# A change to a kernel

A Trainium2 kernel in raw Bass. Each change is traced through the code before it is run; then its result is given, and at the end why.

## The inputs

From the reference program:

~~~python
kernel_name = 'mk_macaron_d1_jaxref_r4_37a46c'
_drawn_inputs = setup_inputs
def setup_inputs(seed: int=0):
    np.random.seed(seed)
    _w = jnp.asarray
    def _L0_attn_setup():
        import jax, jax.numpy as jnp
        import numpy as np
        H = 16
        def _split_heads(t):
            B, N, D = t.shape
            return t.reshape(B, N, H, D // H).transpose(0, 2, 1, 3)
        key = jax.random.key(seed)
        ks = jax.random.split(key, 9)
        B, N, D = (4, 1024, 256)
        mk = lambda k, shape: jax.random.normal(k, shape, dtype=jnp.float32) * 0.02
        return {'x': jax.random.normal(ks[0], (B, N, D), dtype=jnp.float32), 'Wq': mk(ks[1], (D, D)), 'bq': mk(ks[2], (D,)), 'Wk': mk(ks[3], (D, D)), 'bk': mk(ks[4], (D,)), 'Wv': mk(ks[5], (D, D)), 'bv': mk(ks[6], (D,)), 'Wo': mk(ks[7], (D, D)), 'bo': mk(ks[8], (D,))}
    _L0_attn_in = _L0_attn_setup()
    def _L0_ffn_setup():
        import jax, jax.numpy as jnp
        import numpy as np
        E = 8
        K = 2
        CF = 1.25
        key = jax.random.key(seed)
        kx, kr, kg, ku, kd = jax.random.split(key, 5)
        D, F = (256, 1024)
        x = jax.random.normal(kx, (4, 512, D), dtype=jnp.float32)
        router_w = 0.02 * jax.random.normal(kr, (E, D), dtype=jnp.float32)
        wg = jax.random.normal(kg, (E, D, F), dtype=jnp.float32) / np.sqrt(D)
        wu = jax.random.normal(ku, (E, D, F), dtype=jnp.float32) / np.sqrt(D)
        wd = jax.random.normal(kd, (E, F, D), dtype=jnp.float32) / np.sqrt(F)
        return {'x': x, 'router_w': router_w, 'wg': wg, 'wu': wu, 'wd': wd}
    _L0_ffn_in = _L0_ffn_setup()
    _d = {'L0_attn_x': _L0_attn_in['x'], 'L0_attn_Wq': _L0_attn_in['Wq'], 'L0_attn_bq': _L0_attn_in['bq'], 'L0_attn_Wk': _L0_attn_in['Wk'], 'L0_attn_bk': _L0_attn_in['bk'], 'L0_attn_Wv': _L0_attn_in['Wv'], 'L0_attn_bv': _L0_attn_in['bv'], 'L0_attn_Wo': _L0_attn_in['Wo'], 'L0_attn_bo': _L0_attn_in['bo'], 'L0_ffn_router_w': _L0_ffn_in['router_w'], 'L0_ffn_wg': _L0_ffn_in['wg'], 'L0_ffn_wu': _L0_ffn_in['wu'], 'L0_ffn_wd': _L0_ffn_in['wd']}
    _x0 = _d['L0_attn_x']
    _d['L0_attn_x'] = jax.random.normal(jax.random.fold_in(jax.random.key(seed), 1), (4, 2048, 256), dtype=_x0.dtype)
    del _x0
    return _d
def setup_inputs(seed=0):
    import zlib
    import numpy as np
    out = dict(_drawn_inputs(seed))
    spreads = {}
    factors = {'L0_attn_Wq': 26.057,
     'L0_attn_bq': 200.0,
     'L0_attn_Wv': 8.0,
     'L0_attn_bv': 5.917,
     'L0_attn_Wo': 6.276}
    for name, (base, spread) in spreads.items():
        noise = np.random.default_rng([zlib.crc32(name.encode()), seed]).standard_normal(out[name].shape)
        drawn = base * np.exp(spread * noise) if base else spread * noise
        out[name] = jnp.asarray(drawn.astype(out[name].dtype))
    for name, factor in factors.items():
        out[name] = (out[name] * factor).astype(out[name].dtype)
    return out
~~~

## The kernel

This version passes the check below. Parts that the changes do not touch are left out, as marked.

~~~python
import concourse.bass as bass
from concourse import mybir
from contextlib import ExitStack
from collections import namedtuple
def macaron_block(nc, x, wq, bq, wv, bv, wo, bo, router_w, wg, wu, wd, out):
    f32, f16, b16, i32, u32, i16 = (mybir.dt.float32, mybir.dt.float16, mybir.dt.bfloat16,
                               mybir.dt.int32, mybir.dt.uint32, mybir.dt.int16)
    ALU, ACT, AX = mybir.AluOpType, mybir.ActivationFunctionType, mybir.AxisListType
    add, sub, mult = ALU.add, ALU.subtract, ALU.mult
    P = 128
    B, SEQ, D = x.shape
    N = B * SEQ
    E, _, F = wg.shape
    C = int(1.25 * N / E)
    NT = N // P
# ... lines 16 to 45 left out
    ROUNDS = 5
# ... lines 47 to 60 left out
    with ctx:
# ... lines 62 to 65 left out
        bank = [ctx.enter_context(nc.psum_tensor(f"bank{i}", [P, 512], f32)) for i in range(8)]
# ... lines 67 to 96 left out
        cuts_at = sb("cuts_at", [P, ROUNDS, RADIX], f32)
# ... lines 98 to 106 left out
        t1 = sb("t1", [P, NT, E], f32)
# ... lines 108 to 112 left out
        wS = sb("wS", [P, 4 * P], f32)
# ... lines 114 to 137 left out
        v4 = sb("v4", [P, NT], f32)
# ... lines 139 to 160 left out
        ties = t1[:, :, :].rearrange("p t e -> p (t e)")
# ... lines 162 to 205 left out
        def ffn_sems(p):
            names = ("loaded kept stat_ready rstd_ready xn_ready hi_ready lo_ready turned turned_ok cent_ready "
                     "logit_ready logit_out dstep ex_ready w_ready route_turned masked signed parts_ready counted cuts_ready ranked "
# ... lines 209 to 213 left out
            scaled = "ab".index(p)
            only_first = ("loaded", "amax_ready", "amax_all")
            return namedtuple("FfnSems", names + ["first", "scaled"])(
                *(None if scaled and n in only_first else sem(f"{n}_{p}") for n in names), first, scaled)
        class Chain:
            def __init__(self, eng, sm):
                self.eng, self.sm, self.base, self.n = eng, sm, 0, 0
            def mark(self, ins):
                self.n += 1
                return ins.then_inc(self.sm, 1)
            def wait(self):
                self.eng.wait_ge(self.sm, self.base + self.n)
            def step(self, ins):
                self.mark(ins)
                self.wait()
# ... lines 229 to 237 left out
        at_names = ("x_in stat rstd xn hi lo q cent ex qs qhi qlo ekhi eklo gt gt_out "
# ... lines 239 to 274 left out
        def bc(ap, axis, n):
            ap = ap.unsqueeze(axis)
            shape = list(ap.shape)
            shape[axis] = n
            return ap.to_broadcast(shape)
# ... lines 280 to 282 left out
            a, z = CHUNKS[u // FT]
            return (z - a) * P
        def wait_for(eng, sm, n):
            if not (isinstance(n, int) and n <= 0):
                eng.wait_ge(sm, n)
        def tiles(ap, t, n):
            return ap[:, t:t + n] if isinstance(t, int) else ap[:, bass.ds(t, n)]
        def two_moments(v, r, pair, t):
            two = tiles(xs, t + 2 * pair, 2).rearrange("p t d -> p d t")
            return v.bn_stats(moments[:, r, 2 * pair:2 * pair + 2, :].rearrange("p g s -> p (g s)"), two)
        def variance_of(v, r, part=slice(0, G4)):
            return v.tensor_scalar(rstd[:, r, part], moments[:, r, part, 2], XSCALE ** -2 / D, EPS * XSCALE ** -2, mult, add)
        def batches(eng, body):
            body(-1, range(QUADS))
            body(0, range(QUADS))
            with eng.Fori(0, B - 2) as i:
                body(i + 1, range(QUADS))
            body(B - 1, range(QUADS - 1))
        def quad(b, j):
            b, j = b + j // QUADS, j % QUADS
            return None if isinstance(b, int) and not 0 <= b < B else (b, j)
        def quads(b, j):
            s = j + 1
            return [quad(b, s + n) for n in (3, 2, 1, 0, -1, -1 - QUADS)]
        def nothing(n):
            pass
        def route_part(ap, h):
            return ap[:, 0:PAIR * FIRST] if h == 0 else ap[:, PAIR * FIRST:NT]
        def in_batches(b):
            return not isinstance(b, int) or 0 <= b < B
        at_rows = [rows[:, j] for j in range(RING)]
        at_xt = [xt2[:, :, :, :, :].rearrange("p h t c n -> p (h t) c n"),
                 wgu[1][:, :, :, :].rearrange("p a k f -> p (a k f)")[:, 0:G4 * 2 * D].rearrange(
                     "p (t c n) -> p t c n", t=G4, c=2 * KD)]
        def turned_by(q):
            b, j = q
            return 16 * (QUADS // 2 * b + j // 2 + 1)
        def made(n):
            return n + 1 if not isinstance(n, int) or n > 0 else n
        def opens(b, j):
            return isinstance(b, int) and b == 0 and j == 0
        HALVED = (slice(0, G4 // 2), slice(G4 // 2, G4))
        xt2_flat = xt2[:, :, :, :, :].rearrange("p h t c n -> p h (t c n)")
        FIRST = STEPS - 2
        TURN_BANK = (0, 3)
        SPLIT_FROM = 2
        AMAX_AT = {9: (0,), 14: (1,), 15: (2, 3), 16: (4, 5), 17: (6,), 18: (7, 8), 19: (9, 10), 20: (11,)}
        AMAX_JOIN = 21
# ... lines 331 to 336 stand in the diff
        def _(pool):
            gs = Chain(pool, s_gstep)
            gs.mark(pool.memset(ident[:, :], 0.0))
            gs.step(pool.memset(ident16[:, :], 0.0))
            for m in (ident, ident16):
                gs.mark(pool.affine_select(out=m[:, :], in_=m[:, :], compare_op=ALU.not_equal, fill=1.0, base=0,
                                           pattern=[[-1, P]], channel_multiplier=1))
            for S in sems:
                for sm, n in ((S.turned_ok, 2), (S.lo_ready, 2), (S.logit_out, 1),
                              (S.s_ready, 2), (S.h32_ready, 2), (S.h_ready, HB), (S.d_out, 2), (S.d_ready, 1),
                              (S.piece_used, 2)):
                    pool.sem_inc(sm, n)
            pool.sem_inc(at.x2, 2)
            small = dict(allow_small_or_imprecise_dtypes=True)
            gs.mark(pool.iota(edesc[:, :], [[-1, E]], base=E, channel_multiplier=0, **small))
            gs.step(pool.memset(mhalf[:, :], -0.5))
            gs.mark(pool.iota(slot_a[:, :], [[1, P]], base=0, channel_multiplier=0, **small))
            gs.mark(pool.iota(slot_b[:, :], [[P, ST]], base=P, channel_multiplier=0, **small))
            gs.mark(pool.iota(val[:, :, 0], [[1, NT]], base=1, channel_multiplier=0, **small))
            gs.mark(pool.iota(val[:, :, 1], [[0, NT]], base=0, channel_multiplier=1, **small))
            gs.mark(pool.memset(ones_sq[:, :], 1.0))
            for r in range(ROUNDS):
                gs.mark(pool.iota(cuts_at[:, r, 0:CUTS], [[RADIX ** (ROUNDS - 1 - r), CUTS]],
                                  base=RADIX ** (ROUNDS - 1 - r), channel_multiplier=0, **small))
            gs.step(pool.memset(cuts_at[:, :, CUTS:], 0.0))
            gs.mark(pool.tensor_scalar(cuts_at[:, :, BY_DVE:CUTS], cuts_at[:, :, BY_DVE:CUTS], 0.5, None, sub))
            pool.wait_ge(s_boot, 2)
            for k in range(CUTS):
                gs.mark(pool.tensor_scalar(enough[:, k, :], sel8[:, :], float(C) - (0 if k < BY_DVE else N / 2) - NEVER,
                                           NEVER, mult, add))
            for m, weight in enumerate((1.0, -0.5)):
                gs.mark(pool.tensor_scalar(sel16[:, m, :], sel8[:, :], weight, None, mult))
# ... lines 369 to 374 stand in the diff
                pool.tensor_tensor(hot_v[:, r], bc(hot_b[:, r], 2, 2), bc(val[:, at, :], 3, ST), mult).then_inc(S.hot_v_ready, 1)
            def gather(S, n, units=None):
                pool.wait_ge(S.ids_ready, n + 1)
                settle(pool)
                for j, blocks in enumerate(PARTS):
                    for s in blocks:
                        if units is not None:
                            pool.wait_ge(S.u_ready, units + READ_AT + 1 + s // 2)
                            settle(pool)
                        pool.indirect_dma_start(
                            out=gat_w[:, s, :], out_offset=None, in_=rows_d,
                            in_offset=bass.IndirectOffsetOnAxis(ap=id_next[:, s:s + 1], axis=0),
                            bounds_check=N - 1).then_inc(gathered[j], 16)
            def expert(S, e, dst, last):
                if not last:
                    for i in range(LP):
                        list_piece(S, e + 1, i)
                    gather(S, e + 1, UNITS * e)
                for s in range(ST):
                    pool.wait_ge(S.d_out, ST * e + s + 1 + 2)
                    settle(pool)
                    pool.indirect_dma_start(
                        out=dst, out_offset=bass.IndirectOffsetOnAxis(ap=id_cur[:, s:s + 1], axis=0),
                        in_=stage[:, s, :], in_offset=None, bounds_check=N - 1, compute_op=add).then_inc(S.added, 16)
                pool.wait_ge(S.added, 16 * ST * e + 16 * ST)
                pool.sem_inc(S.landed, 1)
            def ffn(S, dst, head, beside):
                def power(q, r):
                    pool.wait_ge(S.stat_ready, q + 1)
                    pool.tensor_tensor(rstd[:, r, :], rstd[:, r, :], mhalf[:, :], ALU.pow).then_inc(S.rstd_ready, 1)
                def low(q, r):
                    pool.wait_ge(S.hi_ready, q + 1)
                    j = q % RING
                    pool.tensor_tensor(rows[:, j, :, D:2 * D], xn[:, r, :, :], rows[:, j, :, 0:D],
                                       sub).then_inc(S.lo_ready, 1)
                def step(i, beside):
                    power(2 * i + 1, 1)
                    low(2 * i, 0)
                    beside(2 * i)
                    power(2 * i + 2, 0)
                    low(2 * i + 1, 1)
                    beside(2 * i + 1)
                power(0, 0)
                beside(-1)
                for i in range(head):
                    step(i, beside)
                for i in range(head, STEPS - 1):
                    step(i, nothing)
# ... lines 423 to 428 stand in the diff
                pool.wait_ge(S.kept, 16 * (1 if S is sems[0] else B * QUADS))
                pool.sem_inc(S.landed, 1)
                with pool.Fori(0, E - 1) as e:
                    expert(S, e, dst, False)
                expert(S, E - 1, dst, True)
            def power(b, j):
                q, r = QUADS * b + j, j % 2
                for n, part in enumerate(HALVED) if opens(b, j) else ((made(q + 1) - 1, slice(0, G4)),):
                    pool.wait_ge(at.stat, n + 1)
                    pool.tensor_tensor(rstd[:, r, part], rstd[:, r, part], mhalf[:, part], ALU.pow).then_inc(at.rstd, 1)
                    pool.wait_ge(at.rstd, 2 * n + 1)
                    pool.tensor_tensor(nmean[:, r, part], nmean[:, r, part], rstd[:, r, part], mult).then_inc(at.rstd, 1)
            def norm_low(b, j, halves=(0, 1)):
                q = QUADS * b + j
                for n, part in [(n, HALVED[n]) for n in halves] if opens(b, j) else ((made(q + 1) - 1, slice(0, G4)),):
                    pool.wait_ge(at.hi, n + 1)
                    pool.tensor_tensor(at_rows[j][:, part, D:2 * D], xn[:, j % 2, part, :], at_rows[j][:, part, 0:D],
                                       sub).then_inc(at.lo, 1)
            def queries_low(b, j):
                pool.wait_ge(at.qhi, QUADS * b + j + 1)
                pool.tensor_tensor(qrow[:, j % 2, :, D:2 * D], qb[:, j % 2], qrow[:, j % 2, :, 0:D],
                                   sub).then_inc(at.qlo, 1)
            def keys_low(b, j):
                pool.wait_ge(at.ekhi, QUADS * b + j + 1)
                pool.tensor_tensor(ekrow[:, j % 2, :, D:2 * D], ekb[:, j % 2], ekrow[:, j % 2, :, 0:D],
                                   sub).then_inc(at.eklo, 1)
            def body(b, steps):
                for j in steps:
                    far, ahead, _, now, _, _ = quads(b, j)
                    if ahead and opens(*ahead):
                        norm_low(*ahead, (0,))
                        power(*far)
                        norm_low(*ahead, (1,))
                    elif ahead:
                        norm_low(*ahead)
                    if far and not (ahead and opens(*ahead)):
                        power(*far)
                    if now:
                        keys_low(*now)
                        queries_low(*now)
            ffn(sems[0], x1_d, 0, nothing)
            batches(pool, body)
            ffn(sems[1], of, 4, nothing)
        @block.sync
        def _(sp):
            sp.dma_start(rw8[:, :], router_w).then_inc(s_rwld, 16)
            sp.dma_start(wq32[:, :, :], wq.rearrange("(k p) d -> p k d", p=P)).then_inc(s_rwld, 16)
            sp.dma_start(bq32[:, :], bq.unsqueeze(0).to_broadcast([2, D])).then_inc(s_rwld, 16)
# ... lines 477 to 519 left out
            def turn_rows(S, n, units=None):
                for j, blocks in enumerate(PARTS):
# ... lines 522 to 536 left out
                    if units is not None and not S.scaled and j in (1, 2):
# ... lines 538 to 606 left out
            batches(sp, body)
            last = (B - 1) * QUADS
            turn_q(B - 1, QUADS - 1)
            keep(last - 2)
            keep(last - 1)
            for i in range(3):
                store_rows(sems[1], i)
            keep(last)
            keep(last + 1)
            store_rows(sems[1], 3)
            keep(last + 2)
            store_rows(sems[1], 4)
            keep(last + 3)
            for i in range(5, STEPS):
                store_rows(sems[1], i)
            sp.wait_ge(at.out, 2 * B * QUADS)
            first_raw(sems[1])
            experts(sems[1])
        @block.scalar
        def _(act):
            def split_hi(m, h, done):
                r, hi, _ = halves(m, h)
                act.activation(hi, r, ACT.Copy, scale=sc_next[:, m:m + 1] if m < 2 else sc_cur[:, 2:3]).then_inc(done, 1)
            def ffn_in(S, head, beside):
                def high(i, r):
                    q = 2 * i + r
                    j = q % RING
                    if q >= RING:
                        act.wait_ge(rows_stored[j], stored(S, j, q // RING))
                    elif S is sems[1]:
                        act.wait_ge(at.gt, (B - 1) * QUADS + j + 1)
                    act.wait_ge(S.xn_ready, q + 1)
                    act.activation(rows[:, j, :, 0:D], xn[:, r, :, :], ACT.Copy).then_inc(S.hi_ready, 1)
                def turned(q):
                    for k in range(2):
                        act.wait_ge(S.turned, 2 * q + k + 1)
                        wait_for(act, S.logit_ready, 2 * q + k - 1)
                        act.activation(xt2_flat[:, k, :], bank16[TURN_BANK[k]], ACT.Copy).then_inc(S.turned_ok, 1)
                def logits_out(i):
                    act.wait_ge(S.logit_ready, 4 * i + 4)
                    act.activation(col(lg, PAIR * i, PAIR).rearrange("p t e -> p (t e)"), bank[2][:, 0:PAIR * E], ACT.Copy,
                                   scale=rws[:, 6:7]).then_inc(S.logit_out, 1)
                def step(i, beside):
                    high(i, 0)
                    turned(2 * i - 1)
                    beside(2 * i)
                    high(i, 1)
                    logits_out(i - 1)
# ... lines 655 to 661 stand in the diff
                high(0, 1)
                beside(0)
                turned(0)
                beside(1)
                for i in range(1, 1 + head):
                    step(i, beside)
                for i in range(1 + head, STEPS - 1):
                    step(i, nothing)
                high(STEPS - 1, 0)
                turned(2 * STEPS - 3)
                high(STEPS - 1, 1)
                logits_out(STEPS - 2)
                exponentials(0)
                turned(2 * STEPS - 2)
# ... lines 676 to 681 stand in the diff
                        act.activation(masks[:, k, :], key, ACT.Sign, scale=-1.0, bias=cand[:, k:k + 1]).then_inc(S.signed, 1)
                    act.wait_ge(S.counted, 2 * r + 1)
                    act.activation(parts[:, :], bank[4][:, 0:CUTS * E], ACT.Copy).then_inc(S.parts_ready, 1)
            def unit_silu(S, e, u):
                act.wait_ge(S.g_ready, UNITS * e + u + 1)
                act.wait_ge(S.h32_ready, UNITS * e + u + 1)
                w = wide(u)
                act.activation(act_s[:, u % 2, 0:w], bank[u % 2][:, 0:w], ACT.Silu,
                               scale=sc_cur[:, 3:4]).then_inc(S.s_ready, 1)
            def unit_hi(S, e, u):
                c, f = divmod(u, FT)
                act.wait_ge(S.h32_ready, UNITS * e + u + 1 + 2)
                act.activation(hid[:, 0, f, SPAN[c]], h32[:, u % HB, 0:wide(u)], ACT.Copy).then_inc(S.hhi_ready, 1)
            def expert(S, e, last):
                act.wait_ge(S.cur_ready, e + 1)
                for u in range(UNITS):
                    unit_silu(S, e, u)
                    if u:
                        unit_hi(S, e, u - 1)
                    if u in DOWN_HI_AT:
                        h = DOWN_HI_AT.index(u)
                        if h == 0:
                            act.wait_ge(S.raw_d, 16 * e + 16)
                            act.wait_ge(S.d_ready, ST * e + 1)
                        split_hi(2, h, S.d_hi)
                unit_hi(S, e, UNITS - 1)
                for s in range(ST):
                    act.wait_ge(S.d_ready, ST * e + s + 1 + 1)
                    if s == 0:
                        act.wait_ge(S.landed, e + 1)
                        act.wait_ge(S.wfac_ready, e + 1)
                    act.activation(stage[:, s, :], bank[4 + s % 2][:, 0:D], ACT.Copy,
                                   scale=w_fac[:, s:s + 1]).then_inc(S.d_out, 1)
                    k = s - SPLIT_FROM
                    if not last and 0 <= k < 4:
                        if k == 0:
                            act.wait_ge(S.scales_ready, e + 2)
                        if k < 2:
                            act.wait_ge((S.raw_g, S.raw_u)[k], 16 * e + 32)
                        split_hi(k % 2, k // 2, S.gu_hi)
            def ffn(S, head, beside):
                if S is sems[0]:
                    act.wait_ge(s_boot, 6)
                    act.activation(rwh[:, 0, :], rw8[:, :], ACT.Copy, scale=rws[0:E, 0:1]).then_inc(s_boota, 1)
                else:
                    act.wait_ge(at.q, 2 * B * QUADS)
                ffn_in(S, head, beside)
                act.wait_ge(S.scales_ready, 1)
# ... lines 730 to 736 left out
                for s in range(BY_PE):
                    act.wait_ge(S.counted, 4 * ROUNDS + s + 1)
                    act.activation(xT[:, :, s * P:(s + 1) * P], bank16[s][:, 0:2 * KD * P].rearrange("p (c t) -> p c t", t=P),
                                   ACT.Copy).then_inc(turned[0], 16)
# ... lines 741 to 744 left out
            def norm_x(b, j):
                q, r = QUADS * b + j, j % 2
                for n, part in enumerate(HALVED) if opens(b, j) else ((made(q + 1) - 1, slice(0, G4)),):
# ... lines 748 to 753 left out
                    if opens(b, j):
                        act.wait_ge(at.xn, n + 1)
                        act.activation(at_rows[j][:, part, 0:D], xn[:, r, part, :], ACT.Copy).then_inc(at.hi, 1)
            def norm_hi(b, j):
# ... lines 758 to 762 left out
                act.activation(at_rows[j][:, :, 0:D], xn[:, r, :, :], ACT.Copy).then_inc(at.hi, 1)
            def queries_exp(b, j):
                act.wait_ge(at.cent, QUADS * b + j + 1)
                act.activation(qb[:, j % 2], qb[:, j % 2], ACT.Exp, scale=rws[:, 7:8]).then_inc(at.ex, 1)
# ... lines 767 to 773 left out
            def queries_hi(b, j):
# ... lines 775 to 777 left out
                act.activation(qrow[:, r, :, 0:D], qb[:, r], ACT.Copy).then_inc(at.qhi, 1)
            def m2_hi(m):
                act.wait_ge(at.m_scale, m + 1)
                act.activation(m2h[:, 0], m2f, ACT.Copy, scale=mx2[:, 2:3]).then_inc(at.m_hi, 1)
            def products_out(m):
                act.wait_ge(at.gt, QUADS * (m + 1))
                act.activation(gt_s, bank[4][:, :].rearrange("p (k d) -> p k d", k=KD), ACT.Copy,
# ... lines 785 to 810 left out
            act.activation(wq16[:, 0, :, :], wq32[:, :, :], ACT.Copy, scale=rws[:, 1:2])
            act.activation(bq_part[:, 0], bq32[:, :], ACT.Copy, scale=rws[0:2, 1:2]).then_inc(s_boota, 1)
# ... lines 813 to 815 left out
        def _(dve):
# ... lines 817 to 819 left out
            bs.step(dve.tensor_copy(same_e[:, :].rearrange("p (t e) -> p t e", e=E), bc(sel8[:, :], 1, TC)))
# ... lines 821 to 842 left out
            def attention_constants():
# ... lines 844 to 853 left out
                bs.step(dve.tensor_copy(same_h[:, :].rearrange("p (h d) -> p h d", d=DH), bc(sel_h[:, :], 2, DH)))
            def weight_amax(S, m, n, i):
                q = KD * F // 4
                if i == 0:
                    dve.wait_ge((S.raw_g, S.raw_u, S.raw_d)[m], 16 * n + 16)
                ch = dve.tensor_reduce(am4[:, m, i:i + 1], raw[m][:, i * q:(i + 1) * q], AX.X, ALU.max,
                                       apply_absolute_value=True)
                return ch
# ... lines 862 to 864 left out
            def weight_scales(S, ch, n):
                kept = col(sc_all, n)[:, 0]
                if S.scaled:
# ... lines 868 to 881 left out
            def ffn_in(S, ch, wait_x, head, beside):
# ... lines 883 to 887 left out
                def variance(r):
                    variance_of(dve, r).then_inc(S.stat_ready, 1)
                def means(i, r):
                    dve.wait_ge(S.rstd_ready, 2 * i + r + 1)
                    ch.mark(dve.tensor_tensor(mean_r[:, r, :], moments[:, r, :, 1], rstd[:, r, :], mult))
                def norm(i, r, tile):
                    if tile == 0:
                        dve.wait_ge(S.lo_ready, 2 * i + r + 1)
                    ins = dve.scalar_tensor_tensor(xn[:, r, tile, :], tiles(xs, i * PAIR + r * G4 + tile, 1)[:, 0],
                                                   rstd[:, r, tile:tile + 1],
                                                   mean_r[:, r, tile:tile + 1].to_broadcast([P, D]), mult, sub)
                    if tile == G4 - 1:
                        ins.then_inc(S.xn_ready, 1)
                def turn(i, r):
                    n = r ^ 1
                    stats(i + r, n)
                    means(i, r)
                    ch.wait()
                    settle(dve)
                    norm(i, r, 0)
                    variance(n)
                    norm(i, r, 1)
                    norm(i, r, 2)
                    norm(i, r, 3)
                def step(i, beside):
                    for r in range(2):
                        turn(i, r)
                        beside(4 * i + 2 * r + 1)
                        beside(4 * i + 2 * r + 2)
                stats(0, 0)
                ch.wait()
                variance(0)
                beside(0)
                for i in range(head):
                    step(i, beside)
                for i in range(head, STEPS - 1):
                    step(i, nothing)
                turn(STEPS - 1, 0)
                means(STEPS - 1, 1)
                ch.wait()
                for tile in range(G4):
                    norm(STEPS - 1, 1, tile)
            def route(S, ch):
                def top_two(h):
                    lgs, mask, ex, rest = (route_part(t, h) for t in (lg, top_mask, t1, t3))
                    m1, m2, m3, m4 = (route_part(t, h) for t in (v1, v2, v3, v4))
                    ed = bc(edesc[:, :], 1, PAIR * (FIRST if h == 0 else STEPS - FIRST))
# ... lines 935 to 945 stand in the diff
                    second = lgs
                    ch.mark(dve.tensor_tensor(second, rest, bc(m3, 2, E), ALU.is_equal))
                    ch.step(dve.scalar_tensor_tensor(m4, m1, 1e-6, m3, mult, add))
# ... lines 949 to 967 stand in the diff
                ch.step(dve.tensor_scalar(highs, bits, HALF_BITS, None, ALU.logical_shift_right))
                dve.tensor_copy(key, highs).then_inc(S.cuts_ready, 1)
                dve.wait_ge(S.cuts_ready, 1)
                def masks_of(r):
                    for k in range(BY_DVE):
                        dve.tensor_scalar(masks[:, k, :], key, cand[:, k:k + 1], None, ALU.is_ge).then_inc(S.masked, 1)
                    if r % ROUNDS < ROUNDS - 1:
                        ch.mark(dve.tensor_scalar(next_cuts[:, :], cuts_at[:, r % ROUNDS + 1, :], cand[:, CUTS:], None, add))
                def digit_of(r):
                    dve.wait_ge(S.counted, 2 * r + 2)
                    ch.step(dve.scalar_tensor_tensor(over[:, :], bank[2][:, 0:CUTS * E], 1.0,
                                                     enough[:, :, :].rearrange("p k e -> p (k e)"), mult, ALU.is_ge,
                                                     accum_out=digit[:, :]))
                def cuts_of(r):
                    step = float(RADIX ** (ROUNDS - 1 - r % ROUNDS))
                    dve.scalar_tensor_tensor(cand[:, :], digit[:, :].to_broadcast([P, RADIX]), step, next_cuts[:, :],
                                             mult, add).then_inc(S.cuts_ready, 1)
# ... lines 985 to 1003 stand in the diff
                found(ROUNDS - 1, thr_f[:, :])
                ch.mark(dve.tensor_scalar(thr_i[:, 0:1], thr_f[:, :], float(LOWS), None, mult))
                ch.mark(dve.tensor_scalar(thr_f[:, :], thr_f[:, :], float(LOWS), None, mult))
                ch.step(dve.tensor_copy(cand[:, :], cuts_at[:, 0, :]))
                ch.step(dve.scalar_tensor_tensor(kT[:, :], highs, thr_f[:, :], lows, sub, add))
                dve.tensor_scalar(key, kT[:, :], float(LOWS - 1), -1.0, ALU.min, ALU.max).then_inc(S.cuts_ready, 1)
# ... lines 1010 to 1017 stand in the diff
                ch.step(dve.scalar_tensor_tensor(thr_i[:, 1:2], digit[:, :], 1.0, cand[:, CUTS:], mult, add))
                ch.step(dve.tensor_tensor(thr_i[:, 0:1], thr_i[:, 0:1], thr_i[:, 1:2], ALU.bitwise_or))
                if not S.scaled:
                    dve.tensor_reduce(am[:, :], am4[:, :, :], AX.X, ALU.max).then_inc(S.amax_ready, 1)
                thr = thr_i[:, 0:1].bitcast(f32)
                ch.mark(dve.tensor_scalar(kT[:, :], wS[:, :], thr, None, ALU.is_gt))
                ch.step(dve.tensor_scalar(rT[:, :], wS[:, :], thr, None, ALU.is_equal))
                dve.tensor_tensor_scan(wS[:, :], kT[:, :], kT[:, :], 0.0, add, ALU.max).then_inc(S.ranked, 1)
                dve.tensor_tensor_scan(ties[:, :], rT[:, :], rT[:, :], 0.0, add, ALU.max).then_inc(S.ranked, 1)
                if not S.scaled:
                    weight_top(S, 0)
                dve.wait_ge(S.offset_ready, 1)
                ch.step(dve.tensor_scalar(tot[:, 0:1], bank[4][:, 0:1], HALF, None, add))
                ch.mark(dve.scalar_tensor_tensor(kT[:, :], wS[:, :], tot[:, 0:1], kT[:, :], add, mult))
                dve.wait_ge(S.offset_ready, 2)
                ch.step(dve.tensor_scalar(tot[:, 1:2], bank[2][:, 0:1], HALF, None, add))
                ch.step(dve.scalar_tensor_tensor(rT[:, :], ties[:, :], tot[:, 1:2], rT[:, :], add, mult))
                dve.tensor_tensor(rT[:, :], rT[:, :], kT[:, :], add).then_inc(S.ranked, 1)
                weight_scales(S, ch, 0)
                dve.wait_ge(S.route_turned, 2)
                positions(ch, 0, 1)
            def positions(ch, e, n):
                t = t2[:, :, :].rearrange("p t e -> p (t e)")[:, 0:n * NT].rearrange("p (e t) -> p e t", t=NT)
                p = pos_b[:, e:e + n, :]
                back = bank[5][:, :].rearrange("p (t e) -> p e t", e=E)[:, e:e + n]
                ch.step(dve.tensor_scalar(t, back, 1.0 / P, ROUND, mult, add))
                ch.step(dve.tensor_scalar(p, t, ROUND, float(P), sub, mult))
                for twin in range(2):
                    ch.mark(dve.scalar_tensor_tensor(pos_a[:, e:e + n, :, twin], back, HALF, p, add, sub))
                ch.wait()
            def list_piece(S, n, i):
                r, at = i % 2, slice(i * LT, (i + 1) * LT)
                pa, pb = col(pos_a[:, :, at, :], n)[:, 0], col(pos_b[:, :, at], n)[:, 0]
                dve.wait_ge(S.piece_used, LP * n + i + 1)
                dve.tensor_tensor(hot_b[:, r], bc(slot_b[:, :], 1, LT), bc(pb, 2, ST),
                                  ALU.is_equal).then_inc(S.hot_b_ready, 1)
                dve.tensor_tensor(hot_a[:, r].rearrange("p t (a x) -> p t a x", x=2), bc(pa, 2, P // 2),
                                  bc(slot_a[:, :].rearrange("p (a x) -> p a x", x=2), 1, LT),
                                  ALU.is_equal).then_inc(S.hot_a_ready, 1)
            def first_list(S):
                dve.tensor_tensor(first_b, bc(slot_b[:, :], 1, NT), bc(pos_b[:, 0, :], 2, ST),
                                  ALU.is_equal).then_inc(S.hot_b_ready, LP)
                for i in range(LP):
                    r, at = i % 2, slice(i * LT, (i + 1) * LT)
                    dve.wait_ge(S.piece_used, i + 1)
                    dve.tensor_tensor(hot_a[:, r].rearrange("p t (a x) -> p t a x", x=2), bc(pos_a[:, 0, at, :], 2, P // 2),
                                      bc(slot_a[:, :].rearrange("p (a x) -> p a x", x=2), 1, LT),
                                      ALU.is_equal).then_inc(S.hot_a_ready, 1)
                    if i in (0, 1):
# ... lines 1067 to 1069 left out
                        dve.tensor_tensor(first_v[:, half], bc(first_b[:, half], 2, 2), bc(val[:, half, :], 3, ST),
# ... lines 1071 to 1089 left out
            def current(S, ch, e):
# ... lines 1091 to 1094 left out
                ch.wait()
                dve.tensor_scalar(sc_cur[:, 3:4], sc_next[:, 3:4], 1.0 / XSCALE, None, mult).then_inc(S.cur_ready, 1)
            def expert(S, ch, e, last):
                n = e + 1
                for u in range(UNITS):
# ... lines 1100 to 1116 left out
                    for k in () if S.scaled else AMAX_AT.get(u, ()):
                        ch.mark(weight_amax(S, k // 4, n, k % 4))
# ... lines 1119 to 1122 left out
                    if u == AMAX_JOIN and not S.scaled:
                        ch.wait()
# ... lines 1125 to 1133 left out
            def ffn(S, wait_x, head, beside):
                ch = Chain(dve, S.dstep)
                ffn_in(S, ch, wait_x, head, beside)
                route(S, ch)
# ... lines 1138 to 1145 left out
                with dve.Fori(0, E - 1) as e:
                    ch.enter(e, 3 + 1 + 2 + (0 if S.scaled else 12 + 1 + 4))
# ... lines 1148 to 1151 left out
            def attention_start():
# ... lines 1153 to 1158 left out
                ch.mark(dve.scalar_tensor_tensor(bvo[:, :, :], bc(bo_b[:, :], 1, KD), 1.0 / (H * HS), bvo[:, :, :], mult, add))
            def stats(b, j):
                q, r = QUADS * b + j, j % 2
                if opens(b, j):
                    for n, part in enumerate(HALVED):
                        dve.wait_ge(x1_first[n], 16)
                        ch.mark(two_moments(dve, r, n, 0))
                        ch.wait()
# ... lines 1167 to 1180 left out
                ch.wait()
# ... lines 1182 to 1195 left out
            def center(b, j):
# ... lines 1197 to 1201 left out
                ch.wait()
                wait_for(dve, at.qlo, q - 1)
                for k in range(2):
                    i = dve.tensor_tensor(q3[:, part[k]], by_head(bank[2 + k][:, :]), bc(qmax[:, part[k]], 2, DH), sub)
                i.then_inc(at.cent, 1)
            def sum_heads(b, j):
                dve.wait_ge(at.ex, QUADS * b + j + 1)
                ch.step(dve.tensor_reduce(qsum, heads_of(j), AX.X, add))
            def soften(b, j):
                q3 = heads_of(j)
                ch.step(dve.reciprocal(qsum, qsum))
                dve.scalar_tensor_tensor(q3, q3, HS * QTOP, bc(qsum, 2, DH), mult, mult).then_inc(at.qs, 1)
            def m2_ctx(m):
                dve.wait_ge(at.ctx, m + 1)
                dve.tensor_tensor(ctm, bank[6][:, 0:KD * P].rearrange("p (k d) -> p k d", k=KD),
                                  bc(same_h[:, :], 1, KD), mult).then_inc(at.ctm, 1)
            def m2_out(m):
# ... lines 1219 to 1222 left out
                ch.wait()
# ... lines 1224 to 1234 left out
            def m2_sums(m):
                dve.wait_ge(at.gt, QUADS * (m + 1))
                ch.step(dve.reciprocal(zr[:, :], bank[5][:, 0:KD]))
# ... lines 1238 to 1293 left out
        def _(pe):
# ... lines 1295 to 1329 left out
                def step(i, beside):
                    logits(2 * i - 1, 1)
                    turn(2 * i, 0)
                    beside(2 * i)
                    pe.wait_ge(S.logit_out, i + 1)
                    logits(2 * i, 0)
                    turn(2 * i + 1, 1)
                    beside(2 * i + 1)
# ... lines 1338 to 1354 left out
            def route(S):
                pe.wait_ge(s_const, 1)
                pe.wait_ge(S.w_ready, 2)
                back = bank[5][:, :].rearrange("p (c g e) -> p g c e", g=G4, e=E)
                for g in range(G4):
                    last = pe.transpose(bank[3][:, g * P:(g + 1) * P], wT[:, g * P:(g + 1) * P], ident[:, :])
                last.then_inc(S.route_turned, 1)
                def tally(r, k, last):
                    if k < BY_DVE:
                        pe.wait_ge(S.masked, BY_DVE * r + k + 1)
                    else:
                        pe.wait_ge(S.signed, (CUTS - BY_DVE) * r + k - BY_DVE + 1)
                    for g in range(4):
                        mm = pe.matmul(bank[4][:, k * E:(k + 1) * E], masks[:, k, g * P:(g + 1) * P],
                                       sel16[:, k // BY_DVE, :], start=(g == 0), stop=(g == 3))
                    if last:
                        mm.then_inc(S.counted, 1)
                for r in range(2 * ROUNDS):
                    order = (0, 1, 2, BY_DVE, 3, BY_DVE + 1, 4)
                    for k in order:
                        tally(r, k, k == order[-1])
                    pe.wait_ge(S.parts_ready, r + 1)
                    pe.matmul(bank[2][:, 0:CUTS * E], ones_sq[:, :], parts[:, :], start=True, stop=True).then_inc(S.counted, 1)
                if not S.scaled:
                    weight_turn(S, 0)
                pe.wait_ge(S.ranked, 1)
                pe.matmul(bank[4][:, 0:1], before_e[:, :], wS[:, 4 * P - 1:4 * P], start=True,
                          stop=True).then_inc(S.offset_ready, 1)
                pe.matmul(bank[2][:, 0:1], same_e[:, :], wS[:, 4 * P - 1:4 * P], start=True, stop=False)
                pe.wait_ge(S.ranked, 2)
                pe.matmul(bank[2][:, 0:1], before_e[:, :], ties[:, 4 * P - 1:4 * P], start=False,
                          stop=True).then_inc(S.offset_ready, 1)
                if not S.scaled:
                    weight_spread(S, 0)
                pe.wait_ge(S.ranked, 3)
                for g in range(G4):
                    last = pe.transpose(back[:, g], rT[:, g * P:(g + 1) * P], ident[:, :])
                last.then_inc(S.route_turned, 1)
# ... lines 1393 to 1430 left out
            def ffn(S, head, beside):
                ffn_in(S, head, beside)
                route(S)
# ... lines 1434 to 1575 left out
~~~

## The check

Each version is built for the chip and then run in the instruction-level simulator with its race detector on. The run must end, and the outputs must be finite and agree with the reference within bounds. A version can fail by a data race, a semaphore race, a deadlock, NaN or inf, wrong values, a read of memory that it has not written, or a refusal by the build. The simulator fills memory that was never written with NaN and refuses most reads of bytes that still belong to an earlier tile.

## Change 1, to the kernel above

~~~diff
--- before.py
+++ after.py
@@ -331,6 +331,7 @@
         PIECE_AT = {u: i for i, u in enumerate((6, 7, 8, 9, 10, 11, 12, 13))}
         PE_PIECE_AT = {u + 2: i for u, i in PIECE_AT.items()}
         READ_AT = 16
+        SHADOW = ((5, 6), (7, 8), (9,), (10,), (11,))
         DOWN_HI_AT = (1, 4)
         DOWN_LO_AT = (2, 5)
         @block.gpsimd
@@ -369,6 +370,11 @@
             gs.step(pool.affine_select(out=before_e[:, :], in_=same_e[:, :], compare_op=ALU.is_gt, fill=0.0, base=0,
                                        pattern=[[1, P]], channel_multiplier=-1))
             pool.sem_inc(s_const, 1)
+            def route(S):
+                for h in range(2):
+                    ex, m4 = route_part(t1, h), route_part(v4, h)
+                    pool.wait_ge(S.cent_ready, 2 * h + 2)
+                    pool.tensor_tensor(ex, ex, bc(m4, 2, E), mult).then_inc(S.ex_ready, 1)
             def list_piece(S, n, i):
                 r, at = i % 2, slice(i * LT, (i + 1) * LT)
                 pool.wait_ge(S.hot_b_ready, LP * n + i + 1)
@@ -423,6 +429,7 @@
                 power(2 * STEPS - 1, 1)
                 low(2 * STEPS - 2, 0)
                 low(2 * STEPS - 1, 1)
+                route(S)
                 for j in range(RING):
                     pool.wait_ge(rows_stored[j], stored(S, j, 2 * STEPS // RING + (G4 if j == 0 else 0)))
                 gather(S, 0)
@@ -655,7 +662,7 @@
                     turned(2 * i)
                     beside(2 * i + 1)
                 def exponentials(h):
-                    act.wait_ge(S.cent_ready, h + 1)
+                    act.wait_ge(S.cent_ready, 2 * h + 1)
                     act.activation(route_part(t1, h), route_part(lg, h), ACT.Exp).then_inc(S.ex_ready, 1)
                 high(0, 0)
                 beside(-1)
@@ -676,6 +683,8 @@
                 turned(2 * STEPS - 1)
                 logits_out(STEPS - 1)
                 exponentials(1)
+                act.wait_ge(S.route_turned, 1)
+                act.activation(wS[:, :], bank[3][:, :], ACT.Copy)
                 for r in range(2 * ROUNDS):
                     act.wait_ge(S.cuts_ready, r + 1)
                     for k in range(BY_DVE, CUTS):
@@ -935,11 +944,11 @@
                     dve.wait_ge(S.logit_out, (FIRST if h == 0 else STEPS) + 1)
                     ch.step(dve.tensor_reduce(m1, lgs, AX.X, ALU.max))
                     dve.tensor_tensor(lgs, lgs, bc(m1, 2, E), sub).then_inc(S.cent_ready, 1)
-                    dve.wait_ge(S.cent_ready, h + 1)
+                    dve.wait_ge(S.cent_ready, 2 * h + 1)
                     ch.step(dve.scalar_tensor_tensor(mask, lgs, 0.0, ed, ALU.is_equal, mult))
                     ch.step(dve.tensor_reduce(m2, mask, AX.X, ALU.max))
                     ch.step(dve.tensor_tensor(mask, mask, bc(m2, 2, E), ALU.is_equal))
-                    dve.wait_ge(S.ex_ready, h + 1)
+                    dve.wait_ge(S.ex_ready, 2 * h + 1)
                     ch.mark(dve.scalar_tensor_tensor(rest, mask, -2.0, ex, mult, add))
                     ch.step(dve.tensor_reduce(m1, ex, AX.X, add))
                     ch.step(dve.tensor_reduce(m3, rest, AX.X, ALU.max))
@@ -949,19 +958,25 @@
                     ch.mark(dve.tensor_tensor(second, second, ed, mult))
                     ch.step(dve.tensor_scalar(m4, m4, 1.0, None, add))
                     ch.mark(dve.tensor_reduce(m2, second, AX.X, ALU.max))
-                    ch.step(dve.reciprocal(m4, m4))
-                    ch.mark(dve.tensor_tensor(second, second, bc(m2, 2, E), ALU.is_equal))
-                    ch.step(dve.tensor_tensor(ex, ex, bc(m4, 2, E), mult))
+                    dve.reciprocal(m4, m4).then_inc(S.cent_ready, 1)
+                    ch.wait()
+                    ch.step(dve.tensor_tensor(second, second, bc(m2, 2, E), ALU.is_equal))
                     ch.step(dve.tensor_tensor(mask, mask, second, add))
+                    dve.wait_ge(S.ex_ready, 2 * h + 2)
                     chunks = slice(0, 2 * FIRST) if h == 0 else slice(2 * FIRST, TC)
                     dve.tensor_tensor(wT[:, :].rearrange("p (g c e) -> p g c e", g=G4, e=E)[:, :, chunks],
                                       ex.rearrange("p (c g) e -> p g c e", g=G4),
                                       mask.rearrange("p (c g) e -> p g c e", g=G4), mult).then_inc(S.w_ready, 1)
+                def amax_part(n):
+                    if not S.scaled and n < 12:
+                        ch.mark(weight_amax(S, n // 4, 0, n % 4))
                 top_two(0)
                 top_two(1)
                 if not S.scaled:
                     dve.wait_ge(s_const, 1)
                 ch.step(dve.tensor_copy(cand[:, :], cuts_at[:, 0, :]))
+                for n in range(2):
+                    amax_part(n)
                 dve.wait_ge(S.route_turned, 1)
                 bits = bank[3][:, :].bitcast(i32)
                 highs, lows = kT[:, :].bitcast(i32), rT[:, :].bitcast(i32)
@@ -985,19 +1000,16 @@
                     dve.wait_ge(S.cuts_ready, r + 2)
                 def found(r, to):
                     ch.step(dve.scalar_tensor_tensor(to, digit[:, :], 1.0, cand[:, CUTS:], mult, add))
-                def amax_part(n):
-                    if not S.scaled and n < 12:
-                        ch.mark(weight_amax(S, n // 4, 0, n % 4))
                 for r in range(ROUNDS):
                     masks_of(r)
                     if r == 0:
-                        ch.mark(dve.tensor_copy(wS[:, :], bank[3][:, :]))
+                        amax_part(2)
                     if r == 1:
                         ch.mark(dve.tensor_scalar(lows, bits, LOWS - 1, None, ALU.bitwise_and))
                     if r == 2:
                         ch.mark(dve.tensor_scalar(highs, bits, (LOWS - 1) << HALF_BITS, None, ALU.bitwise_and))
                     if r >= 3:
-                        amax_part(r - 3)
+                        amax_part(r)
                     digit_of(r)
                     if r < ROUNDS - 1:
                         cuts_of(r)
@@ -1010,8 +1022,8 @@
                 dve.wait_ge(S.cuts_ready, ROUNDS + 1)
                 for r in range(ROUNDS, 2 * ROUNDS):
                     masks_of(r)
-                    for n in range(2):
-                        amax_part(2 + 2 * (r - ROUNDS) + n)
+                    for n in SHADOW[r - ROUNDS]:
+                        amax_part(n)
                     digit_of(r)
                     if r < 2 * ROUNDS - 1:
                         cuts_of(r)
~~~

### Trace

1. The hunks in order:
 - `SHADOW` is a new tuple naming amax parts 5 to 11, one entry per second-half round.
 - Pool gains `route(S)`, which waits `cent_ready`, multiplies a part of `t1` by `v4` in place and increments `ex_ready`. It is called after the last `low`.
 - ACT `exponentials(h)` now waits `cent_ready` at 2h+1.
 - After `exponentials(1)`, ACT waits `route_turned` 1 and copies `bank[3]` into `wS`, with no increment of its own.
 - DVE `top_two` has new wait values. The reciprocal increments `cent_ready`, and the multiply moves to Pool.
 - `amax_part` moves up, and parts 0 and 1 now run before the `route_turned` wait.
 - The DVE copy of `bank[3]` to `wS` goes, part 2 takes its place, and rounds 3 and 4 take parts 3 and 4.
 - Rounds 5 to 9 take the parts in `SHADOW`.

2. Can `cent_ready` be met by the wrong increment? DVE alone increments it. For h=0 the subtract gives 1 and the reciprocal gives 2; for h=1 they give 3 and 4. ACT waits for 1 and 3, DVE for 1 and 3, Pool for 2 and 4. The subtract of h=1 stands after DVE's `dve.wait_ge(S.ex_ready, 2 * h + 2)` of h=0, so it cannot run early. The counts agree.

3. `ex_ready` now has two incrementing engines, so can Pool's increment stand in for ACT's? ACT gives 1 after `cent_ready` 1. Pool needs `cent_ready` 2, whose reciprocal follows DVE's wait for `ex_ready` 1, so Pool gives 2. ACT's second exponential needs `cent_ready` 3, which follows DVE's wait for 2, so ACT gives 3. Pool needs `cent_ready` 4, after DVE's wait for 3, so it gives 4. One sequence, 1 to 4, is possible. No semaphore race.

4. Are the bytes of Pool's multiply ordered?
 - `ex` is written by ACT's Exp; DVE waits for that before the reciprocal, and Pool waits for the reciprocal.
 - DVE's reads of `ex`, for `rest` and the sum `m1`, sit behind `ch.step` waits before the reciprocal.
 - `m4` is written by `dve.reciprocal(m4, m4).then_inc(S.cent_ready, 1)`, and no later line of that half writes it.
 - While Pool writes `ex`, DVE works on `second`, which is `lgs`, and on `mask`. The `wT` product waits `ex_ready` 2h+2.
 - `ties` aliases `t1`, but its scan comes long after that wait.
 - `t1` and `v4` are f32 SBUF tensors, so Pool, which the Trainium skill's PSUM page bars from PSUM, touches none here. The broadcast shape is [P, n, E] on both inputs.

5. DVE's chain: the reciprocal leaves the chain, but `ch.wait()` still covers the marked reduction into `m2`. Then `second` is compared and stepped, and `mask` is added and stepped. The earlier `ch.step` on `m4 + 1` covers the reciprocal's input. Nothing there reads a value before its step.

6. Can Pool's new waits close a cycle? Pool reaches `route` after `low(2 * STEPS - 1, 1)`. That needs ACT's `high(STEPS - 1, 1)`, which stands before `exponentials(0)` on ACT and needs `xn_ready` from DVE's `ffn_in`. DVE's `top_two` comes after `ffn_in`. On ACT, `exponentials(0)` needs only the first subtract, and the last `turned` and `logits_out` calls need PE. ACT's new wait for `route_turned` 1 needs `w_ready` 2, hence `ex_ready` 4 from Pool, all independent of later ACT work. No cycle appears.

7. The amax schedule: 0 and 1 early, 2 at r=0, 3 at r=3, 4 at r=4, then (5, 6), (7, 8), (9,), (10,), (11,) for r=5 to 9. Each of the 12 parts occurs once. Parts 0, 4 and 8 have i=0 and carry the waits on `raw_g`, `raw_u` and `raw_d`; part 8 now comes at r=6. The loads on the sync queue are in left-out lines, so whether one depends on route work is not shown. All marks are covered by the `ch.step` calls before `dve.tensor_reduce(am[:, :], am4[:, :, :], AX.X, ALU.max)`. `amax_part` is defined before its first call.

8. Is `wS` complete before DVE reads it in `is_gt`? ACT's copy has no increment, but the Sign activations after it increment `signed`. PE's tally of round 0 waits for `signed`, and DVE waits for `counted`. The Trainium skill's TensorE page says ACT's queue is strict FIFO, and the kernel rests on the same form with `wq16` followed by `bq_part` and its `s_boota` increment. By the last digit DVE has waited for `counted` 20. In the second pass, the earlier reads of `wS` lie before the `w_ready` chain. The copy is f32 to f32, so `is_equal` against the threshold should keep its exact bits.

9. Does ACT's copy meet another engine in `bank[3]`? PE's four transposes finish before `last.then_inc(S.route_turned, 1)`, so PE is ordered. DVE also holds `dve.wait_ge(S.route_turned, 1)`, and its next engine instruction is `ch.step(dve.tensor_scalar(highs, bits, HALF_BITS, None, ALU.logical_shift_right))`, where `bits = bank[3][:, :].bitcast(i32)`. That reads all 512 columns of `bank[3]` on 128 partitions. ACT, released by the same value of the same semaphore, runs `act.activation(wS[:, :], bank[3][:, :], ACT.Copy)` over the same bytes. No wait stands between the two reads.

10. Could something space them anyway? DVE does its two amax parts before its wait, so it may arrive late, but amax runs only when `not S.scaled`. In the second pass DVE waits straight after the `cand` copy, and ACT is waiting too. Both then start on one increment, and each streams 512 columns, so the reads overlap. Before the change both reads of `bank[3]` were DVE's own, in queue order.

11. Does read against read count? The Trainium skill's PSUM page says that any two different engines of TensorE, ScalarE and VectorE on one bank and quadrant at once raise `PSUM_COLLISION`, ScalarE read with VectorE read included, and that colliding readers mostly get wrong data. So it is a bank conflict on the chip. Later DVE reads of `bits`, at r=1 and r=2, follow `counted` 2, which needs `signed` after the copy, so they are clear. Only the `highs` read collides.

12. Weighing: the semaphore renumbering, Pool's multiply and the amax schedule hold. The one fault found is the unordered ACT and DVE pair on `bank[3]` after `route_turned` 1, met in each ffn pass. Neither access writes the bank, so a detector that looks only for a write in the pair would let it by, and the version would then likely pass. The forecast is a PSUM bank conflict, reported as a data race, with much doubt left.

Verdict before the run: it fails with a data race (chance of passing: 45 in 100).

### Result

The version failed with a data race.

~~~text
PsumBankConflict: PSUM bank conflict (core 0): Activation READ(bank3) and the earlier DVE READ(bank3) both use PSUM bank 3, partitions 0-31, and nothing orders them: the earlier instruction is DVE instruction #181 and engine Activation is only synchronized with DVE instructions through #177.
Prior Instruction I-3645 : DVE TensorScalarPtr wait:S[route_turned_a]>=1 out=[dt.int32@kT_set:[[512, 128], [1, 512]]] in=[dt.int32@bank3_set:[[512, 128], [1, 512]], 15] op0=AluOpType.logical_shift_right reverse0=False op1=AluOpType.bypass reverse1=False apply_transpose=False is_tensor_scalar_addr=False is_scalar_tensor_tensor=False is_tensor_tensor_scan=False negate_second_output=False  update:S[dstep_a]++1
Current Instruction I-1825 : ACT Activation wait:S[route_turned_a]>=1 out=[dt.float32@wS_set:[[512, 128], [1, 512]]] in=[dt.float32@bank3_set:[[512, 128], [1, 512]], 0, 1, 0] func=ActivationFunctionType.Copy 
~~~

## Trying a fix

Step 9 found this: DVE #181, the `highs` shift, and ACT's `wS` copy both read bank 3 after `route_turned_a` reaches 1, with ACT synchronized only through #177. The copy needs `cuts_ready` 1, incremented by DVE's `key` copy after the shift's `ch.step`.

~~~diff
--- before.py
+++ after.py
@@ -685,4 +685,5 @@
                 exponentials(1)
                 act.wait_ge(S.route_turned, 1)
+                act.wait_ge(S.cuts_ready, 1)
                 act.activation(wS[:, :], bank[3][:, :], ACT.Copy)
                 for r in range(2 * ROUNDS):
~~~

The copy now follows the completed shift in both passes, while the `lows` and second `highs` reads still follow it through `signed` and `counted` 2. DVE reaches `cuts_ready` 1 without later ACT work, so no cycle arises, and the next increment needs those signs. The remaining risk is a left-out use of `wS` or bank 3, or a fault in the amax order that this message hid. Chance of passing: 86 in 100.

The patched version passed the check.

The pass confirms that the wait for `cuts_ready` 1 removes the reported pair, and that the simulator accepts the `wS` copy ahead of the Sign activations; the patched version was not run on a chip. The patch cures the fault and keeps the copy on ACT. It gives up the overlap of that copy with DVE's shift, and also with the `key` copy, which does not touch `bank[3]`.

## Why change 1 failed

The rule is the one that step 11 applies: two different engines may not use one PSUM bank in the same 32-partition quadrant unordered, and a pair of reads counts. Before the change the copy of `bank[3]` was DVE's own, behind the shift's `ch.step`, so no second engine read the bank there.

A chip would be harmed when the reads overlap: the colliding readers mostly get wrong data. On this kernel that is not run.

The trace in hindsight. Steps 9 to 11 decided it: the shared wait, the two reads of `bank[3]`, and the page's read-against-read rule. Step 12's doubt, "a detector that looks only for a write", is settled: the checker reports two reads.

The message names the first pass, where step 10 saw two amax parts before DVE's wait; the missing order counted there regardless of timing.

Recounted: `cent_ready` and `ex_ready` each reach 4, `counted` stands at 20 when the last digit is read, and 12 amax parts each occur once.

The patched version keeps Pool's `route`, the amax schedule and ACT's copy, so its pass shows that the simulator accepts these parts. That includes step 8's ordering of `wS` behind ACT's later Sign instructions, and step 7's amax order, which rested on loads in left-out lines.

To carry over. When a PSUM access moves to another engine, list every access by the other engines that no wait orders against it, such as one released by the same semaphore value, and compare bank and 32-partition quadrant, counting a read against a read as a conflict.
